# A change to a kernel

A Trainium2 kernel in raw Bass. Each change is traced through the code before it is run; then its result is given, and at the end why.

## The inputs

The reference program's inputs, by name, type and shape:

~~~text
x: float32 [8, 512, 32, 32]
L0_conv_in_w: float32 [512, 512]
L0_conv_in_b: float32 [512]
L0_conv_c1_w: float32 [256, 256]
L0_conv_c1_b: float32 [256]
L0_conv_c2_w: float32 [256, 256, 2, 2]
L0_conv_c2_b: float32 [256]
L0_conv_c3_w: float32 [256, 256, 2, 2]
L0_conv_c3_b: float32 [256]
L0_conv_out_w: float32 [512, 256]
L0_conv_out_b: float32 [512]
L0_conv_xw1: float32 [40, 256]
L0_conv_dtw1: float32 [256, 8]
L0_conv_dtb1: float32 [256]
L0_conv_Al1: float32 [256, 16]
L0_conv_Dv1: float32 [256]
L0_conv_g1: float32 [256]
L0_conv_be1: float32 [256]
L0_conv_xw2: float32 [40, 256]
L0_conv_dtw2: float32 [256, 8]
L0_conv_dtb2: float32 [256]
L0_conv_Al2: float32 [256, 16]
L0_conv_Dv2: float32 [256]
L0_conv_g2: float32 [256]
L0_conv_be2: float32 [256]
L0_conv_xw3: float32 [40, 256]
L0_conv_dtw3: float32 [256, 8]
L0_conv_dtb3: float32 [256]
L0_conv_Al3: float32 [256, 16]
L0_conv_Dv3: float32 [256]
L0_conv_g3: float32 [256]
L0_conv_be3: float32 [256]
L1_conv_qkv_w: float32 [1536, 512]
L1_conv_h_pos: float32 [32, 1, 512]
L1_conv_w_pos: float32 [1, 32, 512]
L2_conv_dw_w: float32 [512, 1, 3, 3]
L2_conv_dw_b: float32 [512]
L2_conv_ln_g: float32 [512]
L2_conv_ln_b: float32 [512]
L2_conv_off_w: float32 [512, 288]
L2_conv_off_b: float32 [288]
L2_conv_mask_w: float32 [512, 144]
L2_conv_mask_b: float32 [144]
L2_conv_in_w: float32 [512, 512]
L2_conv_in_b: float32 [512]
L2_conv_out_w: float32 [512, 512]
L2_conv_out_b: float32 [512]
~~~

## The kernel

This version passes the check below. Parts that the changes do not touch are left out, as marked.

~~~python
from contextlib import ExitStack
import numpy as np
import concourse.bass as bass
from concourse import mybir
ALU = mybir.AluOpType
ACT = mybir.ActivationFunctionType
AX = mybir.AxisListType
F32 = mybir.dt.float32
BF16 = mybir.dt.bfloat16
I32 = mybir.dt.int32
U32 = mybir.dt.uint32
FOREGROUND = [mybir.EngineType.PE, mybir.EngineType.Activation, mybir.EngineType.DVE, mybir.EngineType.SP]
P = 128
NB, C, H, W = 8, 512, 32, 32
N = H * W
CT = C // P
NH = N // 2
PT = N // P
# ... lines 19 to 25 left out
G, CG, KP = 16, C // 16, 9
# ... lines 27 to 29 left out
ITERS, EPS_T, EPS_D = 20, 1e-12, 1e-12
# ... lines 31 to 49 left out
class Order:
    def __init__(self, eng, sem):
        self.eng, self.sem, self.n = eng, sem, 0
    def mark(self, ins):
        ins.then_inc(self.sem, 1)
        self.n += 1
        return self.n
    def wait(self, n=None):
        self.eng.wait_ge(self.sem, self.n if n is None else n)
    def step(self, ins):
        self.mark(ins)
        self.wait()
class Gather:
    NG = 5
    def __init__(self, bd, image):
        self.bd, self.image, nc = bd, image, bd.nc
# ... lines 66 to 68 left out
        self.stored = self.sems[self.NG + 5:]
# ... lines 70 to 72 left out
        self.split = {}
    def plan(self, units, ticks=0, blocks=0):
        bd, nc, pool = self.bd, self.bd.nc, self.bd.nc.gpsimd
# ... lines 76 to 81 left out
        rows = [(n, k) for n in range(self.issued, min(self.units, self.target + self.NG - 1)) for k in range(KP)]
# ... lines 83 to 99 left out
        bd, nc = self.bd, self.bd.nc
# ... lines 101 to 111 left out
        bd, nc, n = self.bd, self.bd.nc, self.begun
        m, g = n // G, n % G
        gat = bd.gat[n % self.NG]
        blocks, turn = self.split.get(n, (0, 0))
# ... lines 116 to 128 left out
    def rest(self, dve):
        while self.begun < self.target:
            self.weigh(dve)
# ... lines 132 to 142 left out
    def close(self):
        nc = self.bd.nc
        nums = [s.num for s in self.sems]
        with nc.Block() as block:
            @block.gpsimd
            def _(pool):
                pool.dma_reset(range(min(nums), max(nums) + 1))
        self.bd.meet(self.sems)
# ... lines 151 to 167 left out
class Spread:
    def __init__(self, bd, dve, steps):
        self.bg, self.dve, self.steps, self.at = bd.bg, dve, steps, 0
        self.first = self.bg.begun if self.bg else 0
# ... lines 172 to 177 left out
    def end(self):
        if self.bg:
            self.bg.rest(self.dve)
class ScanPass:
# ... lines 182 to 198 left out
    def first(self, d):
        return slice(0, 1) if self.dirs[d] > 0 else slice(self.L - 1, self.L)
class Builder:
    def __init__(self, nc, io):
        self.nc, self.io = nc, io
        self.sems = []
        self.held = ExitStack()
        self.stage = 0
        names = [f"gathered{i}" for i in range(Gather.NG)] + ["gat_prod", "gat_summed", "gat_listed", "gat_granted", "gat_scaled", "dcn_stored0", "dcn_stored1"]
        self.gather_sems = [nc.alloc_semaphore(n) for n in names]
# ... lines 209 to 214 stand in the diff
        return s
    def zero_tables(self, sp):
        zero, wide = self.gat[0], KP * 4 * CG
        flat = self.io["tables"].rearrange("s r f -> (s r f)").rearrange("(p n) -> p n", p=P)
        full = flat.shape[1] // wide
        src = zero[:].rearrange("p (a f) -> p a f", a=1).to_broadcast([P, full, wide])
        sp.dma_start(flat[:, 0:full * wide].rearrange("p (a f) -> p a f", f=wide), src).then_inc(self.table_zero, 16)
        left = flat.shape[1] - full * wide
        if left:
            sp.dma_start(flat[:, full * wide:], zero[:, 0:left]).then_inc(self.table_zero, 16)
    def end_stage(self):
        self.meet(self.sems)
        self.held.close()
        self.sems = []
        self.stage += 1
    def meet(self, sems):
        nums = [s.num for s in sems]
        kept = self.gather_sems if sems is not self.gather_sems else []
# ... lines 233 to 235 left out
    def sb(self, ctx, name, shape, dt=F32):
        return ctx.enter_context(self.nc.sbuf_tensor(f"{name}_{self.stage}", shape, dt))
    def tick(self, eng):
        if self.bg:
            eng.sem_inc(self.bg.granted, 1)
    def scale(self, act, done, of):
        if self.bg:
            self.bg.scale(act, done, of)
    def background(self, block, units, first=None, then=None, ticks=0, blocks=0):
# ... lines 245 to 251 left out
        def _(sp):
            if first:
                first(sp)
            self.bg.keep(sp)
            if then:
                then(sp)
    def gather_only(self, units):
        with Stage(self.nc) as block:
            self.background(block, units)
            @block.vector
            def _(dve):
                self.bg.rest(dve)
# ... lines 264 to 267 left out
        nc, io = self.nc, self.io
        self.PS = ctx.enter_context(nc.psum_tensor("PS", [P, 8, 512], F32))
        self.cols = self.sb(ctx, "cols", [P, NCOL])
        self.ident = self.sb(ctx, "ident", [P, P])
        self.grp = self.sb(ctx, "grp", [P, P])
        self.ones = self.sb(ctx, "ones", [P, P])
# ... lines 274 to 277 left out
        self.eps = self.sb(ctx, "eps", [P, 2])
# ... lines 279 to 288 left out
        self.X = self.sb(ctx, "X", [P, CT, N])
        loaded, made = self.sem("const_loaded"), self.sem("const_made")
        vorder, a_made, a_signed = self.sem("const_order"), self.sem("A_made"), self.sem("A_signed")
        X, cols = self.X, self.cols
        with nc.Block() as block:
            @block.sync
            def _(sp):
                for dst, src in ((cols, io["cols"]), (self.ident, io["ident"]), (self.grp, io["grp"]),
                                 (self.basepos, io["basepos"]), (self.goff, io["goff"]),
                                 (self.sel, io["sel"])):
                    sp.dma_start(dst[:], src[:]).then_inc(loaded, 16)
                sp.dma_start(self.inb2[:], io["in_b2"][:]).then_inc(loaded, 16)
                sp.dma_start(self.omb[:, 0:NOFF], io["off_b"][:].to_broadcast([P, NOFF])).then_inc(loaded, 16)
                sp.dma_start(self.omb[:, NOFF:], io["mask_b"][:].to_broadcast([P, NMSK])).then_inc(loaded, 16)
                sp.wait_ge(made, 1)
# ... lines 304 to 316 left out
            def _(act):
                act.wait_ge(loaded, 16 * 9)
                for i in (1, 2, 3):
                    nc.scalar.activation(self.A[:, i - 1, :], self.col(f"Al{i}", 0, DT * NS), ACT.Exp)\
                        .then_inc(a_made, 1)
                act.wait_ge(a_made, 3)
            @block.gpsimd
            def _(pool):
                pool.wait_ge(a_made, 3)
                nc.gpsimd.tensor_scalar(self.A[:], self.A[:], -1.0, 1.0, ALU.mult, ALU.mult).then_inc(a_signed, 1)
                pool.wait_ge(a_signed, 1)
    def group_norm(self, ctx, tag, XN, sync=None, first=None):
        nc, X, PS = self.nc, self.X, self.PS
# ... lines 330 to 333 left out
        sc = self.sb(ctx, f"gn_sc{tag}", [P, 3, CT])
        stats, summed = self.sem(f"gn_stats{tag}"), self.sem(f"gn_summed{tag}")
        var_ready, sd_ready, order_s = self.sem(f"gn_var{tag}"), self.sem(f"gn_sd{tag}"), self.sem(f"gn_order{tag}")
        with Stage(nc) as block:
            self.background(block, self.share["norm" + tag], first=sync)
            @block.vector
            def _(dve):
                o = Order(dve, order_s)
                spread = Spread(self, dve, 2)
# ... lines 343 to 351 left out
                o.wait()
                o.mark(nc.vector.tensor_copy(ms[:, 0, :], mv[:, :, 0]))
                o.step(nc.vector.tensor_tensor(ms[:, 1, :], mv[:, :, 0], mv[:, :, 0], ALU.mult))
                nc.vector.tensor_tensor(ms[:, 1, :], ms[:, 1, :], mv[:, :, 1], ALU.add).then_inc(stats, 1)
# ... lines 356 to 359 left out
                nc.vector.tensor_tensor(sc[:, 1, :], gm[:, 1, :], sc[:, 0, :], ALU.subtract).then_inc(var_ready, 1)
# ... lines 361 to 367 left out
                o.wait()
            @block.tensor
            def _(pe):
                pe.wait_ge(stats, 1)
                nc.tensor.matmul(PS[:, 0, 0:2 * CT], self.grp[:], ms[:].rearrange("p a t -> p (a t)"),
                                 start=True, stop=True).then_inc(summed, 1)
            @block.scalar
            def _(act):
# ... lines 376 to 381 stand in the diff
            gate = self.sb(ctx, "gate", [P, DT, N])
            f = {i: self.sb(ctx, f"f{i}", [P, DT, LEN[i]]) for i in (1, 2, 3)}
            w_out = self.sb(ctx, "w_out", [P, DT, C])
# ... lines 385 to 391 stand in the diff
                p.f = f[p.fi]
                p.delta = self.sb(ctx, f"delta{p.tag}", [P, DT, p.L])
                p.dx = self.sb(ctx, f"dx{p.tag}", [P, DT, p.L])
                p.y = [p.dx, p.delta]
            with ExitStack() as c2:
                for p in passes:
                    p.xd = self.sb(c2, f"xd{p.tag}", [2 * BC, p.L])
                    p.bc = self.sb(c2, f"bc{p.tag}", [3 * BC, p.L], BF16)
# ... lines 400 to 406 stand in the diff
            gated, proj, added = self.sem("gated"), self.sem("l0_proj"), self.sem("l0_added")
            with Stage(nc) as block:
                self.background(block, self.share["out"])
                @block.vector
                def _(dve):
# ... lines 412 to 414 left out
                    spread = Spread(self, dve, 2 * CT)
                    for g in range(2 * CT):
                        dve.wait_ge(proj, g + 1)
                        x = X[:, g // 2, (g % 2) * NH:(g % 2 + 1) * NH]
                        nc.vector.scalar_tensor_tensor(out=x, in0=PS[:, g, :], scalar=self.col("out_b", g // 2),
                                                       in1=x, op0=ALU.add, op1=ALU.add).then_inc(added, 1)
# ... lines 421 to 423 left out
                def _(pe):
                    pe.wait_ge(gated, DT)
                    for g in range(2 * CT):
                        co, h = g // 2, g % 2
                        for k in range(DT):
                            mm = nc.tensor.matmul(PS[:, g, :], w_out[:, k, co * P:(co + 1) * P],
# ... lines 430 to 436 stand in the diff
        w_c2 = self.sb(ctx, "w_c2", [P, DT, 4, DI])
        w_c3 = self.sb(ctx, "w_c3", [P, DT, 4, DI])
        xin = self.sb(ctx, "xin", [P, DT, N])
        XN = self.sb(ctx, "XN0", [P, CT, N])
        x_loaded, win_loaded, w_loaded = self.sem("x_loaded"), self.sem("win_loaded"), self.sem("l0_w_loaded")
        conv_done, conv_out = self.sem("conv_done"), self.sem("conv_out")
        src = io["x"][bass.ds(b, 1)].rearrange("a (t p) f -> p (a t) f", p=P)
        def loads(sp):
            sp.dma_start(w_in[:], io["in_w"][:]).then_inc(win_loaded, 16)
            for dst, name in ((w_c1, "c1_w"), (w_c2, "c2_w"), (w_c3, "c3_w"),
                              (w_out, "out_w"), (xw, "xw"), (dtw, "dtw")):
                sp.dma_start(dst[:], io[name][:]).then_inc(w_loaded, 16)
        def first_loads(sp):
# ... lines 450 to 457 stand in the diff
        groups += [("c2", co, 0) for co in range(DT)] + [("c3", co, 0) for co in range(DT)]
        need = {"in": 0, "c1": 4, "c2": 12, "c3": 14}
        with Stage(nc) as block:
            self.background(block, self.share["conv"], ticks=16)
            @block.vector
            def _(dve):
                Spread(self, dve, 1).end()
            @block.tensor
            def _(pe):
                pe.wait_ge(win_loaded, 16)
                for n, (kind, co, h) in enumerate(groups):
                    if n == 8:
                        pe.wait_ge(w_loaded, 16 * 6)
                    if max(need[kind], n - 7) > 0:
                        pe.wait_ge(conv_out, max(need[kind], n - 7))
                    half = slice(h * NH, (h + 1) * NH)
                    cs = slice(co * P, (co + 1) * P)
# ... lines 475 to 491 left out
            def _(act):
                for n, (kind, co, h) in enumerate(groups):
                    act.wait_ge(conv_done, n + 1)
                    half = slice(h * NH, (h + 1) * NH)
                    if kind == "in" and co < DT:
                        dst, fn, bias = xin[:, co, half], ACT.Identity, self.col("in_b", co)
                    elif kind == "in":
                        dst, fn, bias = gate[:, co - DT, half], ACT.Silu, self.col("in_b", co)
                    elif kind == "c1":
                        dst, fn, bias = f[1][:, co, half], ACT.Identity, self.col("c1_b", co)
                    else:
                        i = 2 if kind == "c2" else 3
                        dst, fn, bias = f[i][:, co, :], ACT.Identity, self.col(f"{kind}_b", co)
# ... lines 505 to 517 stand in the diff
                    p = passes[i]
                    if i >= 2:
# ... lines 520 to 610 left out
        nc, PS = self.nc, self.PS
# ... lines 612 to 679 left out
                def weigh(k):
                    n, p, t, c = tiles[k]
                    dve.wait_ge(b_done, k + 1)
                    src = p.dx[:, t, :].rearrange("p (a s) -> p a s", a=1).to_broadcast([P, p.nn, p.L])
                    z = p.shaped(dB[k % 2])
                    nc.vector.tensor_tensor(z, z, src, ALU.mult).then_inc(weighed, 1)
# ... lines 686 to 724 left out
        nc, PS = self.nc, self.PS
# ... lines 726 to 728 left out
        mean_done, cent, sq_ready, var_done, ln_ready, rs_ready, fin, order_s = [self.sem(n) for n in names.split()]
# ... lines 730 to 826 left out
        nc, io, PS, X = self.nc, self.io, self.PS, self.X
# ... lines 828 to 846 left out
            def load(sp):
                sp.dma_start(wq[:], io["qkv_w"][:]).then_inc(w_loaded, 16)
# ... lines 849 to 1057 left out
    def l2_prepare_in(self, ctx, b):
        nc, io, PS, X = self.nc, self.io, self.PS, self.X
# ... lines 1060 to 1068 left out
        rs = self.sb(ctx, "rs", [P, N])
        XN = self.sb(ctx, "XN2", [P, CT, N])
        def load(sp):
            for dst, src in ((w_in[:], io["in_w2"]), (w_om[:, :, 0:NOFF], io["off_w"]),
                             (w_om[:, :, NOFF:], io["mask_w"])):
                sp.dma_start(dst, src[:]).then_inc(w_loaded, 16)
            sp.dma_start(io["keep"][bass.ds(b, 1)].rearrange("a p t f -> p (a t) f"), X[:]).then_inc(x_kept, 16)
# ... lines 1076 to 1080 left out
        stored = [self.sem(f"table_stored{i}") for i in range(4)]
# ... lines 1082 to 1090 left out
        with Stage(nc) as block:
# ... lines 1092 to 1167 left out
            def _(dve):
# ... lines 1169 to 1171 left out
                for pair in range(0, CT, 2):
                    before = o.n
                    for n, (dy, dx) in enumerate(taps):
                        for t in (pair, pair + 1):
# ... lines 1176 to 1187 left out
                            ins = nc.vector.scalar_tensor_tensor(out=out, in0=win, scalar=wk, in1=out,
# ... lines 1189 to 1255 left out
        self.bg = Gather(self, b)
# ... lines 1257 to 1262 left out
            def _(dve):
                o = Order(dve, wts_order)
                nc.vector.tensor_copy(idx[:], rowf.rearrange("p (m f) -> p m f", m=PT)).then_inc(self.bg.listed, 1)
                o.mark(nc.vector.tensor_tensor(wts[:, :, 1], e, wx, ALU.mult))
                o.step(nc.vector.tensor_tensor(wts[:, :, 3], low, wx, ALU.mult))
                o.mark(nc.vector.tensor_tensor(wts[:, :, 0], e, wts[:, :, 1], ALU.subtract))
                o.step(nc.vector.tensor_tensor(wts[:, :, 2], low, wts[:, :, 3], ALU.subtract))
                self.bg.rest(dve)
    def l2_output(self, b):
        nc, io, PS, X = self.nc, self.io, self.PS, self.X
        with ExitStack() as ctx:
# ... lines 1274 to 1278 left out
            with Stage(nc) as block:
# ... lines 1280 to 1287 left out
                def _(dve):
                    spread = Spread(self, dve, 1)
                    spread()
                    dve.wait_ge(x_back, 16)
                    for n in range(2 * CT):
                        dve.wait_ge(p_done, n + 1)
                        x = X[:, n // 2, (n % 2) * NH:(n % 2 + 1) * NH]
                        nc.vector.scalar_tensor_tensor(out=x, in0=PS[:, n, :], scalar=self.col("out_b2", n // 2),
                                                       in1=x, op0=ALU.add, op1=ALU.add).then_inc(p_added, 1)
# ... lines 1297 to 1299 left out
                def _(pe):
                    pe.wait_ge(d_loaded, 16)
# ... lines 1302 to 1315 left out
                def _(act):
                    for m in range(PT):
                        act.wait_ge(d_turned, m + 1)
                        nc.scalar.activation(dcnT[:, :, m * P:(m + 1) * P],
# ... lines 1320 to 1525 stand in the diff
    if bd.bg:
        bd.bg.image = b - 1
    bd.layer0(b, first=not bd.bg)
    bd.end_stage()
    bd.layer1()
# ... lines 1531 to 1565 stand in the diff
def _layout(i):
    a = {k: np.asarray(v) for k, v in i.items()}
    L0, L1, L2 = "L0_conv_", "L1_conv_", "L2_conv_"
    out = {"x": a["x"].reshape(NB, C, N)}
# ... lines 1570 to 1574 left out
    rows = np.r_[RDT:KX, 0:RDT]
    out["xw"] = np.ascontiguousarray(np.stack([_tiles(a[L0 + f"xw{k}"][rows].T, DT) for k in (1, 2, 3)], 1))
# ... lines 1577 to 1593 left out
    for name, (_, n) in COLS.items():
# ... lines 1595 to 1601 left out
    out = {"ident": np.eye(P, dtype=f), "sel": np.tile(np.eye(BC, dtype=f), (3, 1))}
# ... lines 1603 to 1612 left out
    out["dist"] = _tiles(np.exp(-d2.astype(f) / f(2.0 * FACTOR * N)).astype(f), PT)
    return out
def kernel(**inputs):
# ... lines 1616 to 1619 left out
    arrays, io = {}, {}
# ... lines 1621 to 1623 left out
        io[name] = nc.dram_tensor(f"in_{name}_dram", a.shape, _mybir.dt.from_np(a.dtype), kind="ExternalInput").ap()
    io["table"] = nc.dram_tensor("corner_table", (TW * TW * G, 4 * CG), _mybir.dt.float32, kind="Internal").ap()
    for name, shape in (("keep", (NB, P, CT, N)), ("dcn", (N, C))):
        io[name] = nc.dram_tensor(f"{name}_scratch", shape, _mybir.dt.float32, kind="Internal").ap()
# ... lines 1628 to 1631 left out
~~~

## The check

Each version is built for the chip and then run in the instruction-level simulator with its race detector on. The run must end, and the outputs must be finite and agree with the reference within bounds. A version can fail by a data race, a semaphore race, a deadlock, NaN or inf, wrong values, a read of memory that it has not written, or a refusal by the build. The simulator fills memory that was never written with NaN and refuses most reads of bytes that still belong to an earlier tile.

## Change 1, to the kernel above

~~~diff
--- before.py
+++ after.py
@@ -209,6 +209,7 @@
         self.bg = None
         self.share = WITHOUT
         self.table_zero = nc.alloc_semaphore("table_zero")
+        self.fetched = [nc.alloc_semaphore(f"late_fetched{i}") for i in range(2)]
     def sem(self, name):
         s = self.held.enter_context(self.nc.semaphore(f"{name}_{self.stage}"))
         self.sems.append(s)
@@ -376,6 +377,7 @@
                 act.wait_ge(var_ready, 1)
                 nc.scalar.activation(sc[:, 2, :], sc[:, 1, :], ACT.Sqrt, bias=self.eps[:, 0:1])\
                     .then_inc(sd_ready, 1)
+        return sc
     def layer0(self, b, first=False):
         nc, PS, X = self.nc, self.PS, self.X
         with ExitStack() as ctx:
@@ -385,7 +387,7 @@
             xw = self.sb(ctx, "xw", [P, 3, DT, KX])
             dtw = self.sb(ctx, "dtw", [RDT, 3, DI])
             with ExitStack() as c2:
-                self.l0_convs(c2, b, gate, f, w_out, xw, dtw, first)
+                self.l0_convs(c2, b, gate, f, w_out, xw, dtw)
             passes = [ScanPass("3", 3, 3, (1, -1)), ScanPass("2", 2, 2, (1, -1)),
                       ScanPass("1f", 1, 1, (1,)), ScanPass("1b", 1, 2, (-1,))]
             for p in passes:
@@ -400,7 +402,7 @@
                 dA = [self.sb(c2, f"dA{i}", [P, N]) for i in range(4)]
                 hs = [self.sb(c2, f"hs{i}", [P, N]) for i in range(2)]
                 hc = [self.sb(c2, f"hc{i}", [P, N]) for i in range(2)]
-                self.l0_steps(passes, xw, dtw, (hs, hc), (dA[0:2], dA[2:4]))
+                self.l0_steps(passes, xw, dtw, (hs, hc), (dA[0:2], dA[2:4]), self.zero_tables if first else None)
                 self.l0_recurrence(passes, dA, hs, hc)
             acc = {i: self.sb(ctx, f"acc{i}", [P, DT, LEN[i]]) for i in (1, 2, 3)}
             self.l0_norms(ctx, passes, acc)
@@ -430,7 +432,7 @@
                                                   acc[1][:, k, h * NH:(h + 1) * NH],
                                                   start=(k == 0), stop=(k == DT - 1))
                         mm.then_inc(proj, 1)
-    def l0_convs(self, ctx, b, gate, f, w_out, xw, dtw, first):
+    def l0_convs(self, ctx, b, gate, f, w_out, xw, dtw):
         nc, io, PS, X = self.nc, self.io, self.PS, self.X
         w_in = self.sb(ctx, "w_in", [P, CT, C])
         w_c1 = self.sb(ctx, "w_c1", [P, DT, DI])
@@ -450,8 +452,6 @@
             for t in range(CT):
                 sp.dma_start(X[:, t, :], src[:, t, :]).then_inc(x_loaded, 16)
             loads(sp)
-            if first:
-                self.zero_tables(sp)
         self.group_norm(ctx, "0", XN, sync=first_loads, first=lambda dve: dve.wait_ge(x_loaded, 16 * CT))
         groups = [("in", co, h) for co in range(CT) for h in range(2)]
         groups += [("c1", co, h) for co in range(DT) for h in range(2)]
@@ -505,13 +505,13 @@
                     nc.scalar.activation(dst, PS[:, n % 8, 0:dst.shape[-1]], fn, bias=bias).then_inc(conv_out, 1)
                     self.tick(act)
                 act.wait_ge(conv_out, len(groups))
-    def l0_steps(self, passes, xw, dtw, ebufs, rbufs):
+    def l0_steps(self, passes, xw, dtw, ebufs, rbufs, begin):
         nc, PS = self.nc, self.PS
         names = "xd_done xd_out lead_out left_out mid_out dt_done sp_in sp_out steps_order"
         xd_done, xd_out, lead_out, left_out, mid_out, dt_done, sp_in, sp_out, order_s = [self.sem(n) for n in names.split()]
         before = [sum(p.halves for p in passes[:i]) for i in range(len(passes) + 1)]
         with Stage(nc) as block:
-            self.background(block, self.share["steps"], blocks=12)
+            self.background(block, self.share["steps"], first=begin, blocks=12)
             @block.tensor
             def _(pe):
                 def rows(i):
@@ -1320,206 +1320,254 @@
                                              PS[:, m, :].rearrange("p (k f) -> p k f", k=CT), ACT.Copy)\
                             .then_inc(d_out, 1)
     def layer3(self, b):
-        nc, io, PS, X = self.nc, self.io, self.PS, self.X
+        with ExitStack() as ctx:
+            U, M, sc, rinv = self.l3_weights(ctx, b)
+            self.l3_power(ctx, b, U, M, sc, rinv, self.X)
+    def layer3_begin(self, b):
+        with ExitStack() as ctx:
+            self.l3_weights(ctx, b, keep=True)
+    def layer3_end(self, b, spare):
         with ExitStack() as ctx:
             U = self.sb(ctx, "U", [P, CT, N])
-            D = self.sb(ctx, "D", [P, PT, N])
-            M = self.sb(ctx, "M", [P, PT, N])
-            usq = [self.sb(ctx, f"usq{i}", [P, N]) for i in range(2)]
-            sqb = self.sb(ctx, "sqb", [P, N])
-            sqc = self.sb(ctx, "sqc", [P, PT])
-            fd = [self.sb(ctx, f"fd{i}", [P, N]) for i in range(2)]
-            cs = self.sb(ctx, "cs", [P, PT])
-            rinv = self.sb(ctx, "rinv", [P, PT])
-            wp = self.sb(ctx, "wp", [P, PT, 32])
-            row = self.sb(ctx, "row", [P, N])
-            raw = self.sb(ctx, "raw", [P, PT])
-            mw = self.sb(ctx, "mw", [P, PT])
-            tot = self.sb(ctx, "tot", [P, 2])
-            rs = self.sb(ctx, "rs3", [P, 3])
-            d_loaded = self.sem("d_loaded")
-            names = ("usq_ready sqb_done sqb_out sqc_done sqc_out gram_done gram_out fd_ready fd_root m_ready "
-                     "w_ready mv_done row0_out row1_out col_done raw_ready tot_done last_done prop_ready "
-                     "out_ready l3_order init3").split()
-            (usq_ready, sqb_done, sqb_out, sqc_done, sqc_out, gram_done, gram_out, fd_ready, fd_root, m_ready,
-             w_ready, mv_done, row0_out, row1_out, col_done, raw_ready, tot_done, last_done, prop_ready,
-             out_ready, order_s, init) = [self.sem(n) for n in names]
-            stored = self.sem("out_stored")
-            def load(sp):
-                sp.dma_start(D[:], io["dist"][:]).then_inc(d_loaded, 16)
-            def fill(dve):
-                nc.vector.memset(wp[:], 0.0).then_inc(init, 1)
-                dve.wait_ge(init, 1)
-            self.group_norm(ctx, "3", U, sync=load, first=fill)
-            with Stage(nc) as block:
-                self.background(block, self.share["gram"], blocks=12)
-                @block.scalar
-                def _(act):
+            M, X, sc, rinv = spare[b % 2]
+            self.l3_power(ctx, b, U, M, sc, rinv, X, spare)
+    def l3_fetch(self, sp, b, spare):
+        io = self.io
+        M, X, sc, rinv = spare[b % 2]
+        for dst, name in ((M, "weighted"), (sc, "scales"), (rinv, "inverses"), (X, "keep")):
+            sp.dma_start(dst[:], io[name][bass.ds(b, 1)].rearrange("a p t f -> p (a t) f") if name != "inverses" else
+                         io[name][bass.ds(b, 1)].rearrange("a p t -> p (a t)")).then_inc(self.fetched[b % 2], 16)
+    def l3_weights(self, ctx, b, keep=False):
+        nc, io, PS, X = self.nc, self.io, self.PS, self.X
+        U = self.sb(ctx, "U", [P, CT, N])
+        D = self.sb(ctx, "D", [P, PT, N])
+        M = self.sb(ctx, "M", [P, PT, N])
+        usq = [self.sb(ctx, f"usq{i}", [P, N]) for i in range(2)]
+        sqb = self.sb(ctx, "sqb", [P, N])
+        sqc = self.sb(ctx, "sqc", [P, PT])
+        fd = [self.sb(ctx, f"fd{i}", [P, N]) for i in range(2)]
+        cs = self.sb(ctx, "cs", [P, PT])
+        rinv = self.sb(ctx, "rinv", [P, PT])
+        d_loaded = self.sem("d_loaded")
+        names = ("usq_ready sqb_done sqb_out sqc_done gram_done gram_out fd_ready fd_root m_ready "
+                 "rinv_ready half_kept l3_order").split()
+        (usq_ready, sqb_done, sqb_out, sqc_done, gram_done, gram_out, fd_ready, fd_root, m_ready,
+         rinv_ready, half_kept, order_s) = [self.sem(n) for n in names]
+        def load(sp):
+            sp.dma_start(D[:], io["dist"][:]).then_inc(d_loaded, 16)
+        sc = self.group_norm(ctx, "3", U, sync=load)
+        def store_half(sp):
+            sp.dma_start(io["keep"][bass.ds(b, 1)].rearrange("a p t f -> p (a t) f"), X[:]).then_inc(half_kept, 16)
+            sp.dma_start(io["scales"][bass.ds(b, 1)].rearrange("a p t f -> p (a t) f"), sc[:]).then_inc(half_kept, 16)
+            rows = io["weighted"][bass.ds(b, 1)].rearrange("a p t f -> p (a t) f")
+            for i in range(PT):
+                sp.wait_ge(m_ready, i + 1)
+                sp.dma_start(rows[:, i, :], M[:, i, :]).then_inc(half_kept, 16)
+            sp.wait_ge(rinv_ready, 1)
+            sp.dma_start(io["inverses"][bass.ds(b, 1)].rearrange("a p t -> p (a t)"), rinv[:]).then_inc(half_kept, 16)
+            sp.wait_ge(half_kept, 16 * (PT + 3))
+        with Stage(nc) as block:
+            self.background(block, self.share["gram"], first=store_half if keep else None, blocks=12)
+            @block.scalar
+            def _(act):
+                for t in range(CT):
+                    if t >= 2:
+                        act.wait_ge(sqb_done, t - 1)
+                    nc.scalar.activation(usq[t % 2][:], U[:, t, :], ACT.Square).then_inc(usq_ready, 1)
+                act.wait_ge(sqb_done, CT)
+                nc.scalar.activation(sqb[:].rearrange("p (h f) -> p h f", h=2), PS[:, 0:2, :], ACT.Copy)\
+                    .then_inc(sqb_out, 1)
+                for i in range(PT):
+                    act.wait_ge(fd_ready, i + 1)
+                    nc.scalar.activation(fd[i % 2][:], fd[i % 2][:], ACT.Sqrt, bias=self.eps[:, 1:2])\
+                        .then_inc(fd_root, 1)
+                    self.scale(act, i + 1, PT)
+            @block.tensor
+            def _(pe):
+                for t in range(CT):
+                    pe.wait_ge(usq_ready, t + 1)
+                    for h in range(2):
+                        mm = nc.tensor.matmul(PS[:, h, :], self.ones[:], usq[t % 2][:, h * NH:(h + 1) * NH],
+                                              start=(t == 0), stop=(t == CT - 1))
+                    mm.then_inc(sqb_done, 1)
+                pe.wait_ge(sqb_out, 1)
+                for i in range(PT):
+                    mm = nc.tensor.matmul(PS[:, 2, i:i + 1], sqb[0:1, i * P:(i + 1) * P], self.ones[0:1, 0:1],
+                                          start=True, stop=True)
+                mm.then_inc(sqc_done, 1)
+                for i in range(PT):
+                    if i >= 2:
+                        pe.wait_ge(gram_out, i - 1)
+                    for h in range(2):
+                        for k in range(CT):
+                            mm = nc.tensor.matmul(PS[:, 4 + 2 * (i % 2) + h, :], U[:, k, i * P:(i + 1) * P],
+                                                  U[:, k, h * NH:(h + 1) * NH],
+                                                  start=(k == 0), stop=(k == CT - 1))
+                    mm.then_inc(gram_done, 1)
+            @block.vector
+            def _(dve):
+                o = Order(dve, order_s)
+                spread = Spread(self, dve, PT)
+                dve.wait_ge(sqc_done, 1)
+                o.step(nc.vector.tensor_copy(sqc[:], PS[:, 2, 0:PT]))
+                dve.wait_ge(sqb_out, 1)
+                dve.wait_ge(d_loaded, 16)
+                def weigh(i):
+                    dve.wait_ge(fd_root, i + 1)
+                    nc.vector.tensor_tensor_reduce(M[:, i, :], fd[i % 2][:], D[:, i, :], 1.0, 0.0, ALU.mult,
+                                                   ALU.add, cs[:, i:i + 1]).then_inc(m_ready, 1)
+                for i in range(PT):
+                    dve.wait_ge(gram_done, i + 1)
+                    if i >= 2:
+                        dve.wait_ge(m_ready, i - 1)
+                    f2 = fd[i % 2][:].rearrange("p (h f) -> p h f", h=2)
+                    nc.vector.scalar_tensor_tensor(out=f2, in0=PS[:, 4 + 2 * (i % 2):6 + 2 * (i % 2), :],
+                                                   scalar=-2.0,
+                                                   in1=sqb[:].rearrange("p (h f) -> p h f", h=2),
+                                                   op0=ALU.mult, op1=ALU.add).then_inc(gram_out, 1)
+                    dve.wait_ge(gram_out, i + 1)
+                    nc.vector.tensor_scalar(fd[i % 2][:], fd[i % 2][:], sqc[:, i:i + 1], 0.0, ALU.add, ALU.max)\
+                        .then_inc(fd_ready, 1)
+                    if i:
+                        weigh(i - 1)
+                    spread()
+                weigh(PT - 1)
+                spread.end()
+                dve.wait_ge(m_ready, PT)
+                o.step(nc.vector.tensor_scalar(cs[:], cs[:], EPS_T, None, ALU.max))
+                nc.vector.reciprocal(rinv[:], cs[:]).then_inc(rinv_ready, 1)
+                dve.wait_ge(rinv_ready, 1)
+        return U, M, sc, rinv
+    def l3_power(self, ctx, b, U, M, sc, rinv, X, spare=None):
+        nc, io, PS = self.nc, self.io, self.PS
+        late = spare is not None
+        wp = self.sb(ctx, "wp", [P, PT, 32])
+        row = self.sb(ctx, "row", [P, N])
+        prop = self.sb(ctx, "prop", [P, N])
+        raw = self.sb(ctx, "raw", [P, PT])
+        mw = self.sb(ctx, "mw", [P, PT])
+        tot = self.sb(ctx, "tot", [P, 2])
+        rs = self.sb(ctx, "rs3", [P, 3])
+        names = ("w_ready mv_done row0_out row1_out col_done raw_ready tot_done last_done out_ready power_order "
+                 "first_w u_ready").split()
+        (w_ready, mv_done, row0_out, row1_out, col_done, raw_ready, tot_done, last_done, out_ready, order_s,
+         first_w, u_ready) = [self.sem(n) for n in names]
+        stored = self.sem("out_stored")
+        def prefetch(sp):
+            if b == 0:
+                self.l3_fetch(sp, b, spare)
+            if b + 1 < BATCHES - 1:
+                self.l3_fetch(sp, b + 1, spare)
+        with Stage(nc) as block:
+            self.background(block, self.share["power"], ticks=ITERS, blocks=10, first=prefetch if late else None,
+                            then=lambda sp: self.store(sp, b, X, out_ready, stored))
+            @block.tensor
+            def _(pe):
+                def total(k):
+                    pe.wait_ge(raw_ready, k + 1)
+                    nc.tensor.matmul(PS[:, 3, 0:PT], self.ones[:], raw[:], start=True, stop=True)\
+                        .then_inc(tot_done, 1)
+                for k in range(ITERS):
+                    if not k:
+                        pe.wait_ge(first_w, 2)
+                    else:
+                        pe.wait_ge(w_ready, k)
+                        pe.wait_ge(row0_out, k)
+                        pe.wait_ge(row1_out, k)
+                    for s in range(2):
+                        for h in range(2):
+                            for j in range(4):
+                                mm = nc.tensor.matmul(PS[32 * j:32 * j + 32, h, :], wp[:, 4 * s + j, :],
+                                                      M[:, 4 * s + j, h * NH:(h + 1) * NH],
+                                                      start=(s == 0), stop=(s == 1), skip_group_check=True)
+                    mm.then_inc(mv_done, 1)
+                    if k:
+                        total(k - 1)
+                    for i in range(PT):
+                        if i % (PT // 2) == 0:
+                            pe.wait_ge((row0_out, row1_out)[i // (PT // 2)], k + 1)
+                        mm = nc.tensor.transpose(PS[:, 4 + i // 4, (i % 4) * P:(i % 4 + 1) * P],
+                                                 row[:, i * P:(i + 1) * P], self.ident[:])
+                    mm.then_inc(col_done, 1)
+                total(ITERS - 1)
+                for h in range(2):
+                    mm = nc.tensor.matmul(PS[:, 6 + h, :], self.ones[:], row[:, h * NH:(h + 1) * NH],
+                                          start=True, stop=True)
+                mm.then_inc(last_done, 1)
+            @block.scalar
+            def _(act):
+                if late:
+                    act.wait_ge(self.fetched[b % 2], 16 * 4 * (b // 2 + 1))
                     for t in range(CT):
-                        if t >= 2:
-                            act.wait_ge(sqb_done, t - 1)
-                        nc.scalar.activation(usq[t % 2][:], U[:, t, :], ACT.Square).then_inc(usq_ready, 1)
-                    act.wait_ge(sqb_done, CT)
-                    nc.scalar.activation(sqb[:].rearrange("p (h f) -> p h f", h=2), PS[:, 0:2, :], ACT.Copy)\
-                        .then_inc(sqb_out, 1)
-                    for i in range(PT):
-                        act.wait_ge(fd_ready, i + 1)
-                        nc.scalar.activation(fd[i % 2][:], fd[i % 2][:], ACT.Sqrt, bias=self.eps[:, 1:2])\
-                            .then_inc(fd_root, 1)
-                        self.scale(act, i + 1, PT)
-                @block.tensor
-                def _(pe):
-                    for t in range(CT):
-                        pe.wait_ge(usq_ready, t + 1)
-                        for h in range(2):
-                            mm = nc.tensor.matmul(PS[:, h, :], self.ones[:], usq[t % 2][:, h * NH:(h + 1) * NH],
-                                                  start=(t == 0), stop=(t == CT - 1))
-                        mm.then_inc(sqb_done, 1)
-                    pe.wait_ge(sqb_out, 1)
-                    for i in range(PT):
-                        mm = nc.tensor.matmul(PS[:, 2, i:i + 1], sqb[0:1, i * P:(i + 1) * P], self.ones[0:1, 0:1],
-                                              start=True, stop=True)
-                    mm.then_inc(sqc_done, 1)
-                    for i in range(PT):
-                        if i >= 2:
-                            pe.wait_ge(gram_out, i - 1)
-                        for h in range(2):
-                            for k in range(CT):
-                                mm = nc.tensor.matmul(PS[:, 4 + 2 * (i % 2) + h, :], U[:, k, i * P:(i + 1) * P],
-                                                      U[:, k, h * NH:(h + 1) * NH],
-                                                      start=(k == 0), stop=(k == CT - 1))
-                        mm.then_inc(gram_done, 1)
-                @block.vector
-                def _(dve):
-                    o = Order(dve, order_s)
-                    spread = Spread(self, dve, PT)
-                    dve.wait_ge(sqc_done, 1)
-                    o.step(nc.vector.tensor_copy(sqc[:], PS[:, 2, 0:PT]))
-                    dve.wait_ge(sqb_out, 1)
-                    dve.wait_ge(d_loaded, 16)
-                    def weigh(i):
-                        dve.wait_ge(fd_root, i + 1)
-                        nc.vector.tensor_tensor_reduce(M[:, i, :], fd[i % 2][:], D[:, i, :], 1.0, 0.0, ALU.mult,
-                                                       ALU.add, cs[:, i:i + 1]).then_inc(m_ready, 1)
-                    for i in range(PT):
-                        dve.wait_ge(gram_done, i + 1)
-                        if i >= 2:
-                            dve.wait_ge(m_ready, i - 1)
-                        f2 = fd[i % 2][:].rearrange("p (h f) -> p h f", h=2)
-                        nc.vector.scalar_tensor_tensor(out=f2, in0=PS[:, 4 + 2 * (i % 2):6 + 2 * (i % 2), :],
-                                                       scalar=-2.0,
-                                                       in1=sqb[:].rearrange("p (h f) -> p h f", h=2),
-                                                       op0=ALU.mult, op1=ALU.add).then_inc(gram_out, 1)
-                        dve.wait_ge(gram_out, i + 1)
-                        nc.vector.tensor_scalar(fd[i % 2][:], fd[i % 2][:], sqc[:, i:i + 1], 0.0, ALU.add, ALU.max)\
-                            .then_inc(fd_ready, 1)
-                        if i:
-                            weigh(i - 1)
-                        spread()
-                    weigh(PT - 1)
-                    spread.end()
-                    dve.wait_ge(m_ready, PT)
-                    o.step(nc.vector.tensor_scalar(cs[:], cs[:], EPS_T, None, ALU.max))
-                    o.step(nc.vector.reciprocal(rinv[:], cs[:]))
-                    o.step(nc.vector.tensor_scalar(wp[:, :, 0], rinv[:], 1.0 / N, None, ALU.mult))
-            with Stage(nc) as block:
-                self.background(block, self.share["power"], ticks=ITERS, blocks=10, then=lambda sp: self.store(sp, b, out_ready, stored))
-                @block.tensor
-                def _(pe):
-                    def total(k):
-                        pe.wait_ge(raw_ready, k + 1)
-                        nc.tensor.matmul(PS[:, 3, 0:PT], self.ones[:], raw[:], start=True, stop=True)\
-                            .then_inc(tot_done, 1)
-                    for k in range(ITERS):
-                        if k:
-                            pe.wait_ge(w_ready, k)
-                            pe.wait_ge(row0_out, k)
-                            pe.wait_ge(row1_out, k)
-                        for s in range(2):
-                            for h in range(2):
-                                for j in range(4):
-                                    mm = nc.tensor.matmul(PS[32 * j:32 * j + 32, h, :], wp[:, 4 * s + j, :],
-                                                          M[:, 4 * s + j, h * NH:(h + 1) * NH],
-                                                          start=(s == 0), stop=(s == 1), skip_group_check=True)
-                        mm.then_inc(mv_done, 1)
-                        if k:
-                            total(k - 1)
-                        for i in range(PT):
-                            if i % (PT // 2) == 0:
-                                pe.wait_ge((row0_out, row1_out)[i // (PT // 2)], k + 1)
-                            mm = nc.tensor.transpose(PS[:, 4 + i // 4, (i % 4) * P:(i % 4 + 1) * P],
-                                                     row[:, i * P:(i + 1) * P], self.ident[:])
-                        mm.then_inc(col_done, 1)
-                    total(ITERS - 1)
-                    for h in range(2):
-                        mm = nc.tensor.matmul(PS[:, 6 + h, :], self.ones[:], row[:, h * NH:(h + 1) * NH],
-                                              start=True, stop=True)
-                    mm.then_inc(last_done, 1)
-                @block.scalar
-                def _(act):
-                    for k in range(ITERS):
-                        act.wait_ge(mv_done, k + 1)
-                        if k:
-                            act.wait_ge(col_done, k)
-                        nc.scalar.activation(row[:, 0:NH], PS[:, 0, :], ACT.Copy).then_inc(row0_out, 1)
-                        self.tick(act)
-                        self.scale(act, k + 1, ITERS)
-                @block.vector
-                def _(dve):
-                    o = Order(dve, order_s)
-                    o.n = 4
-                    spread = Spread(self, dve, ITERS)
-                    def normal(k):
-                        dve.wait_ge(tot_done, k + 1)
-                        o.step(nc.vector.tensor_reduce(tot[:, 0:1], PS[:, 3, 0:PT], AX.X, ALU.add))
-                        o.step(nc.vector.tensor_scalar(tot[:, 1:2], tot[:, 0:1], EPS_T, None, ALU.max))
-                        o.step(nc.vector.reciprocal(rs[:, k % 2:k % 2 + 1], tot[:, 1:2]))
-                    for k in range(ITERS):
-                        dve.wait_ge(mv_done, k + 1)
-                        nc.vector.tensor_copy(row[:, NH:N], PS[:, 1, :]).then_inc(row1_out, 1)
-                        if k:
-                            normal(k - 1)
-                        dve.wait_ge(col_done, k + 1)
-                        o.step(nc.vector.tensor_reduce(
-                            mw[:], PS[:, 4:6, :].rearrange("p a (m j c) -> p (a m) j c", j=4, c=32)[:, :, :, 0],
-                            AX.X, ALU.add))
-                        if k:
-                            last = rs[:, (k - 1) % 2:(k - 1) % 2 + 1]
-                            nc.vector.scalar_tensor_tensor(out=wp[:, :, 0], in0=mw[:], scalar=last,
-                                                           in1=rinv[:], op0=ALU.mult, op1=ALU.mult)\
-                                .then_inc(w_ready, 1)
-                            nc.vector.tensor_scalar(raw[:], mw[:], last, None, ALU.mult)\
-                                .then_inc(raw_ready, 1)
-                        else:
-                            nc.vector.tensor_tensor(wp[:, :, 0], mw[:], rinv[:], ALU.mult).then_inc(w_ready, 1)
-                            nc.vector.tensor_copy(raw[:], mw[:]).then_inc(raw_ready, 1)
-                        spread()
-                    normal(ITERS - 1)
-                    spread.end()
-                    o.step(nc.vector.tensor_tensor(rs[:, 2:3], rs[:, 0:1], rs[:, 1:2], ALU.mult))
-                    dve.wait_ge(last_done, 1)
-                    prop = sqb[:]
-                    o.step(nc.vector.tensor_scalar(prop.rearrange("p (h f) -> p h f", h=2), PS[:, 6:8, :],
-                                                   rs[:, 2:3], None, ALU.mult))
-                    for t in range(CT):
-                        o.mark(nc.vector.tensor_tensor(U[:, t, :], U[:, t, :], prop, ALU.mult))
-                    for t in range(CT):
-                        o.wait(o.n - CT + 1 + t if t == 0 else o.n)
-                        nc.vector.tensor_tensor(X[:, t, :], X[:, t, :], U[:, t, :], ALU.add).then_inc(out_ready, 1)
-    def store(self, sp, b, ready, stored):
+                        nc.scalar.activation(U[:, t, :], X[:, t, :], ACT.Identity, scale=sc[:, 0, t:t + 1],
+                                             bias=sc[:, 1, t:t + 1]).then_inc(u_ready, 1)
+                for k in range(ITERS):
+                    act.wait_ge(mv_done, k + 1)
+                    if k:
+                        act.wait_ge(col_done, k)
+                    nc.scalar.activation(row[:, 0:NH], PS[:, 0, :], ACT.Copy).then_inc(row0_out, 1)
+                    self.tick(act)
+                    self.scale(act, k + 1, ITERS)
+            @block.vector
+            def _(dve):
+                o = Order(dve, order_s)
+                if late:
+                    dve.wait_ge(self.fetched[b % 2], 16 * 4 * (b // 2 + 1))
+                nc.vector.memset(wp[:], 0.0).then_inc(first_w, 1)
+                dve.wait_ge(first_w, 1)
+                nc.vector.tensor_scalar(wp[:, :, 0], rinv[:], 1.0 / N, None, ALU.mult).then_inc(first_w, 1)
+                spread = Spread(self, dve, ITERS)
+                def normal(k):
+                    dve.wait_ge(tot_done, k + 1)
+                    o.step(nc.vector.tensor_reduce(tot[:, 0:1], PS[:, 3, 0:PT], AX.X, ALU.add))
+                    o.step(nc.vector.tensor_scalar(tot[:, 1:2], tot[:, 0:1], EPS_T, None, ALU.max))
+                    o.step(nc.vector.reciprocal(rs[:, k % 2:k % 2 + 1], tot[:, 1:2]))
+                for k in range(ITERS):
+                    dve.wait_ge(mv_done, k + 1)
+                    nc.vector.tensor_copy(row[:, NH:N], PS[:, 1, :]).then_inc(row1_out, 1)
+                    if k:
+                        normal(k - 1)
+                    dve.wait_ge(col_done, k + 1)
+                    o.step(nc.vector.tensor_reduce(
+                        mw[:], PS[:, 4:6, :].rearrange("p a (m j c) -> p (a m) j c", j=4, c=32)[:, :, :, 0],
+                        AX.X, ALU.add))
+                    if k:
+                        last = rs[:, (k - 1) % 2:(k - 1) % 2 + 1]
+                        nc.vector.scalar_tensor_tensor(out=wp[:, :, 0], in0=mw[:], scalar=last,
+                                                       in1=rinv[:], op0=ALU.mult, op1=ALU.mult)\
+                            .then_inc(w_ready, 1)
+                        nc.vector.tensor_scalar(raw[:], mw[:], last, None, ALU.mult)\
+                            .then_inc(raw_ready, 1)
+                    else:
+                        nc.vector.tensor_tensor(wp[:, :, 0], mw[:], rinv[:], ALU.mult).then_inc(w_ready, 1)
+                        nc.vector.tensor_copy(raw[:], mw[:]).then_inc(raw_ready, 1)
+                    spread()
+                normal(ITERS - 1)
+                spread.end()
+                o.step(nc.vector.tensor_tensor(rs[:, 2:3], rs[:, 0:1], rs[:, 1:2], ALU.mult))
+                dve.wait_ge(last_done, 1)
+                o.step(nc.vector.tensor_scalar(prop[:].rearrange("p (h f) -> p h f", h=2), PS[:, 6:8, :],
+                                               rs[:, 2:3], None, ALU.mult))
+                if late:
+                    dve.wait_ge(u_ready, CT)
+                for t in range(CT):
+                    o.mark(nc.vector.tensor_tensor(U[:, t, :], U[:, t, :], prop[:], ALU.mult))
+                for t in range(CT):
+                    o.wait(o.n - CT + 1 + t if t == 0 else o.n)
+                    nc.vector.tensor_tensor(X[:, t, :], X[:, t, :], U[:, t, :], ALU.add).then_inc(out_ready, 1)
+    def store(self, sp, b, X, ready, stored):
         dst = self.io["out"][bass.ds(b, 1)].rearrange("a (t p) f -> p (a t) f", p=P)
         for t in range(CT):
             if ready is not None:
                 sp.wait_ge(ready, t + 1)
-            sp.dma_start(dst[:, t, :], self.X[:, t, :]).then_inc(stored, 16)
+            sp.dma_start(dst[:, t, :], X[:, t, :]).then_inc(stored, 16)
         sp.wait_ge(stored, 16 * CT)
 WITHOUT = {"finish": 1, "norm0": 2, "conv": 6, "steps": 9, "scan": 46, "norms": 6, "out": 2, "norm1": 2, "attention": 34,
            "norm2": 1, "prepare": 18}
-BESIDE = {"finish": 1, "project": 3, "norm3": 1, "gram": 7, "power": 9, "norm0": 2, "conv": 5, "steps": 8, "scan": 42,
-          "norms": 5, "out": 2, "norm1": 1, "attention": 26, "norm2": 1, "prepare": 15}
-LAST = {"project": 3, "norm3": 1, "gram": 7, "power": 14}
+BESIDE = {"finish": 1, "project": 3, "norm3": 1, "gram": 7, "norm0": 2, "conv": 5, "steps": 8, "scan": 45,
+          "norms": 6, "out": 2, "norm1": 1, "attention": 30, "norm2": 1, "prepare": 16}
+LAST = {"power": 17, "project": 0, "norm3": 0, "gram": 0}
 BATCHES = NB
-LATE = 5
 SLOTS = 2
 def image(bd, b, share):
     bd.share = share
@@ -1531,35 +1579,46 @@
     bd.end_stage()
     bd.l2_prepare(b)
     bd.end_stage()
-def rest(bd, b, share):
-    bd.share = share
-    if b == BATCHES - 1:
-        bd.gather_only(PT * G)
-        bd.bg.close()
-        bd.bg = None
+def begin_rest(bd, b):
+    bd.share = BESIDE
+    bd.bg.image = b + 1
     bd.l2_output(b)
     bd.end_stage()
-    bd.layer3(b)
+    bd.layer3_begin(b)
     bd.end_stage()
 def program(nc, io):
     ctx = ExitStack()
     rows = TW * TW * G
-    io = dict(io, tables=nc.dram_tensor("corner_tables", (SLOTS, rows, 4 * CG), F32, kind="Internal").ap(),
-              sampled=nc.dram_tensor("sampled", (NB, N, C), F32, kind="Internal").ap())
+    internal = lambda name, shape: nc.dram_tensor(name, shape, F32, kind="Internal").ap()
+    io = dict(io, tables=internal("corner_tables", (SLOTS, rows, 4 * CG)), sampled=internal("sampled", (NB, N, C)),
+              weighted=internal("weighted", (NB, P, PT, N)), scales=internal("scales", (NB, P, 3, CT)),
+              inverses=internal("inverses", (NB, P, PT)))
     with ctx:
         bd = Builder(nc, io)
         bd.rows = io["tables"].rearrange("s r f -> (s r) f")
         bd.constants(ctx)
         bd.end_stage()
         image(bd, 0, WITHOUT)
-        with nc.Fori(1, LATE + 1) as b:
-            image(bd, b, WITHOUT)
-        for b in range(LATE + 1, BATCHES):
-            image(bd, b, WITHOUT if b == LATE + 1 else BESIDE)
-            bd.bg.image = b
-            rest(bd, b - LATE - 1, BESIDE)
-        for b in range(BATCHES - LATE - 1, BATCHES):
-            rest(bd, b, LAST)
+        image(bd, 1, WITHOUT)
+        begin_rest(bd, 0)
+        with nc.Fori(2, BATCHES) as b:
+            image(bd, b, BESIDE)
+            begin_rest(bd, b - 1)
+        bd.share = LAST
+        bd.bg.image = BATCHES - 1
+        with ExitStack() as late:
+            spare = [(bd.sb(late, f"late_M{i}", [P, PT, N]), bd.sb(late, f"late_X{i}", [P, CT, N]) if i else bd.X,
+                      bd.sb(late, f"late_sc{i}", [P, 3, CT]), bd.sb(late, f"late_rinv{i}", [P, PT])) for i in range(2)]
+            for b in range(BATCHES - 1):
+                bd.layer3_end(b, spare)
+                bd.end_stage()
+        bd.gather_only(PT * G)
+        bd.bg.close()
+        bd.bg = None
+        bd.l2_output(BATCHES - 1)
+        bd.end_stage()
+        bd.layer3(BATCHES - 1)
+        bd.end_stage()
 def _tiles(a, t):
     a = np.asarray(a)
     return np.ascontiguousarray(a.reshape(t, P, *a.shape[1:]).swapaxes(0, 1))
~~~

### Trace

1. The hunks in order.
 - Builder: two semaphores `late_fetched0/1` are allocated.
 - `group_norm` returns `sc` [P,3,CT].
 - `layer0`, `l0_convs`, `l0_steps`: `zero_tables` moves from the norm0 SP stream to the steps SP stream.
 - `layer3` splits into `l3_weights` and `l3_power`, with `layer3_begin` (stores X, sc, M, rinv to DRAM) and `layer3_end` (fetches them).
 - `prop` replaces `sqb` in the power stage. `wp` is filled under `first_w`. The order semaphore there is new.
 - `store` takes X.
 - Shares and `program`: images 2 to 7 run in a `Fori` with `begin_rest(b - 1)`. Seven late power stages follow, then image 7.

2. `zero_tables` reads `self.gat[0]` and raises `table_zero`. Image 0 has `bd.bg` None, so `first=not bd.bg` is true only there. The passing code already handed a `sync` function to `background` with no gather, in norm0, so that path exists. Could gat[0] be overwritten while it is the source? Gathers begin only after `self.bg = Gather(self, b)` in `l2_prepare`, later than steps. The wait on `table_zero` is in omitted lines. No printed line between norm0 and steps touches the tables or gat, so moving the issue later crosses no visible consumer.

3. Shares. BESIDE sums to 1+3+1+7+2+5+8+45+6+2+1+30+1+16 = 128 = PT*G. Does the loop's traced state repeat? Before the loop, image 1 leaves 1 unit (`finish`), then `begin_rest(0)` adds 3+1+7, making 12. In a loop trip, norm0 to prepare give 2+5+8+45+6+2+1+30+1+16 = 116, so 12+116 = 128. The new gather then takes 1+11 = 12 again. Entry and exit agree. Late: 12+17*7 = 131, above 128. Would `rest` run past the end? The old program reached 1+20+5*25 = 146 and then added `gather_only(128)`. The target must therefore be capped in the omitted `plan`, because a uniform overrun would already have failed there. Each key used is present: `power` only under LAST, `finish` in BESIDE and WITHOUT.

4. `store_half` makes SP wait for `m_ready` and `rinv_ready` before `self.bg.keep(sp)`. Can DVE be waiting on a store that SP has not issued? DVE emits `rinv_ready` after `spread.end()`, which weighs gather units. In gram the units are 5 to 11, all with `m = n // 16 = 0`. No pixel tile is completed there, and no second output tile is begun. The `dcn_stored` semaphores have nothing new to report, so the cycle does not form. This needs the share order finish 1, project 3, norm3 1, which holds both before and inside the loop.

5. `half_kept` increments: X, sc, eight M rows, rinv, eleven DMAs, against `16 * (PT + 3)` = 176. Row i goes after `m_ready >= i+1`, raised by the `tensor_tensor_reduce` that writes `M[:, i, :]`. The DMA page of the Trainium skill says only the full count shows that all data landed; the wait is for the full sum. X and sc come from the norm's finished stage. The sources stay allocated until `layer3_begin` exits its context, after that wait. `keep[b]` is read by `l2_output` (`dve.wait_ge(x_back, 16)`) before being rewritten here.

6. `l3_weights` DVE. `o.step` on sqc gives order 1 and on cs gives 2. `reciprocal` raises `rinv_ready`, with a DVE wait and the SP wait on it. ACT's sqrt, the gram matmul banks 4 to 7 and the `gram_out` waits are as before. The removed `sqc_out` and similar names have no remaining user.

7. `l3_power`, first trip. DVE does the `wp` memset (`first_w` 1), waits, writes column 0 from rinv (`first_w` 2). PE waits for 2. With `late`, DVE first waits on `fetched`, so PE's read of M is ordered behind the fetch through `first_w`. `power_order` is fresh, so dropping `o.n = 4` is right; keeping it would have waited for uncounted increments. k=0: `mv_done` 1, `row1_out` 1, `col_done` 1, then `wp` is rewritten and `w_ready` 1. k=1: PE waits `w_ready` 1. k=19 is the same, then `total(19)` waits `raw_ready` 20. `prop` is written by an `o.step` before the products.

8. Fetch counts. Each fetch has four DMAs, 64 in all, on `fetched[b % 2]`. b=0: SP fetches 0 and 1, and slots 0 and 1 reach 64; the wait is 16*4*1 = 64. b=1: fetch 2 into slot 0 takes it to 128 while stage 1 waits slot 1 at 64. b=2 waits 128. b=5 fetches 6 and b=6 waits 16*4*4 = 256 on slot 0, whose fetches are 0, 2, 4, 6. b=6 fetches nothing, as 7 < 7 is false. Could stage 1's increments meet stage 0's wait? ACT and DVE passed 64 before `end_stage`, so no. Could fetch 2 overwrite bd.X while output 0 leaves? `store` ends with `sp.wait_ge(stored, 16 * CT)` before that stage closes.

9. A prefetch may still be in flight across `end_stage`. The stage's own semaphores are collected by `self.sem`, while `late_fetched` come from `alloc_semaphore` in the constructor, outside the `min(nums)`-style ranges just as `table_zero` is. The body of `meet` is partly omitted; nothing printed clears `fetched`.

10. ACT rebuilds U with scale `sc[:, 0, t]` and bias `sc[:, 1, t]`, [P,1] operands; the ScalarE page of the Trainium skill gives `func(scale * in + bias)` with such pointers. Whether rows 0 and 1 finally hold the scale and offset is in omitted norm lines; the printed ones show row 1 as variance first and row 2 as its root, which fits a later rewrite. `dve.wait_ge(u_ready, CT)` precedes the products into U and the adds into X, closing both RAW and WAR with ACT.

11. Space. Late, two M of 32 KiB, X1 16, U 16, row 4, prop 4 and wp 1 are 105 KiB beside the permanent tiles. The old layer3 held U 16, D 32, M 32, usq 8, sqb 4, fd 8, row 4, wp 1, also 105. Image 7's `layer3` adds 4 KiB for prop. `spare` closes before that. Conv and scan allocations do not grow.

12. The riskiest new access is the fetch into `spare[b % 2]`, bd.X included, during the neighbouring power stage. It is closed by the `stored` wait, the stage end and the cumulative `fetched` wait. The store loop's possible deadlock is closed by units 5 to 11 staying in one tile. The remaining doubt lies in omitted lines: the norm's `sc` layout and `meet`. The forecast is a pass.

Verdict before the run: it passes the check (chance of passing: 77 in 100).

### Result

The version passed the check. It also gave the right result on a Trainium2 chip.

## Why change 1 passed

A near version failed with a semaphore race:

~~~text
SemaphoreRace: DVE (I-31683) waits for semaphore $113 late_fetched >= 64, which can be met by SP (I-30772) (incremented it to 16), SP (I-30773) (incremented it to 32), SP (I-30774) (incremented it to 48), SP (I-30775) (incremented it to 64) and also by SP (I-30776) (incremented it to 80), SP (I-30777) (incremented it to 96), SP (I-30778) (incremented it to 112), SP (I-30779) (incremented it to 128): on hardware the wait may pass after either.
~~~

From that version to this one:

~~~diff
--- before.py
+++ after.py
@@ -210,5 +210,5 @@
         self.share = WITHOUT
         self.table_zero = nc.alloc_semaphore("table_zero")
-        self.fetched = nc.alloc_semaphore("late_fetched")
+        self.fetched = [nc.alloc_semaphore(f"late_fetched{i}") for i in range(2)]
     def sem(self, name):
         s = self.held.enter_context(self.nc.semaphore(f"{name}_{self.stage}"))
@@ -1337,5 +1337,5 @@
         for dst, name in ((M, "weighted"), (sc, "scales"), (rinv, "inverses"), (X, "keep")):
             sp.dma_start(dst[:], io[name][bass.ds(b, 1)].rearrange("a p t f -> p (a t) f") if name != "inverses" else
-                         io[name][bass.ds(b, 1)].rearrange("a p t -> p (a t)")).then_inc(self.fetched, 16)
+                         io[name][bass.ds(b, 1)].rearrange("a p t -> p (a t)")).then_inc(self.fetched[b % 2], 16)
     def l3_weights(self, ctx, b, keep=False):
         nc, io, PS, X = self.nc, self.io, self.PS, self.X
@@ -1498,5 +1498,5 @@
             def _(act):
                 if late:
-                    act.wait_ge(self.fetched, 16 * 4 * (b + 1))
+                    act.wait_ge(self.fetched[b % 2], 16 * 4 * (b // 2 + 1))
                     for t in range(CT):
                         nc.scalar.activation(U[:, t, :], X[:, t, :], ACT.Identity, scale=sc[:, 0, t:t + 1],
@@ -1513,5 +1513,5 @@
                 o = Order(dve, order_s)
                 if late:
-                    dve.wait_ge(self.fetched, 16 * 4 * (b + 1))
+                    dve.wait_ge(self.fetched[b % 2], 16 * 4 * (b // 2 + 1))
                 nc.vector.memset(wp[:], 0.0).then_inc(first_w, 1)
                 dve.wait_ge(first_w, 1)
~~~

The weakest place is stage b=0, where `prefetch` issues `l3_fetch(sp, 0, spare)` and `l3_fetch(sp, 1, spare)` with no wait between them. Each is four DMAs of 16.

In the near version all eight raise one `late_fetched`. Its message has DVE waiting for 64 while four SP instructions take the count to 64 and four more take it to 128. They are the first eight increments of that semaphore, so the first four are fetch 0 and the others fetch 1. The rule comes from the message and from the DMA page of the Trainium skill: engines finish independently, so increments from a second transfer in flight can fill the count before the first has landed. The wait could then pass with M, sc, rinv or X incomplete.

Here `then_inc(self.fetched[b % 2], 16)` and `wait_ge(self.fetched[b % 2], 16 * 4 * (b // 2 + 1))` separate them. Stage 0 fetches 0 and 1, one on each semaphore; every later stage b fetches at most b+1, which has the other parity. Fetch 2 adds to semaphore 0 only in stage 1, after ACT and DVE passed 64 in stage 0. The last wait on semaphore 0 is 256, the sum of fetches 0, 2, 4 and 6. Buffer reuse holds too: `sp.wait_ge(stored, 16 * CT)` ends each output store before the next stage refills that slot.

The trace in hindsight. The forecast was right. Step 8 decided it: it recounted 64, 128 and 256 and asked whether later increments could meet stage 0's wait, though it did not spell out that a single shared semaphore would fail.

Step 5 is false in "X and sc come from the norm's finished stage": X is last written in `l2_output`, by the `scalar_tensor_tensor` raising `p_added`; only sc comes from the norm.

Step 2 (the `table_zero` wait), step 3 (the cap in `plan`), step 4 (`weigh` and `keep`), step 9 (`meet`) and step 10 (the final rows of sc) rested on left-out lines or inference. The simulator pass and the right result on the chip settle that none broke these runs, without confirming each inferred mechanism.

To carry over. When a change prefetches DMAs for two buffers back to back, check that each in-flight buffer has its own semaphore, or that on a shared one the later fetch's increments are counted by the wait, or ordered after it or after the increments it counts, and that each wait's cumulative count equals all increments issued on that semaphore up to the awaited fetch.
